# A change to a kernel

A Trainium2 kernel in raw Bass. Each change is traced through the code before it is run; then its result is given, and at the end why.

## The inputs

From the reference program:

~~~python
kernel_name = 'mk_adaln_attn_ffn_d1_seqx_r8_a3d344'
~~~

The reference program's inputs, by name, type and shape:

~~~text
x: float32 [4, 256, 256]
fside_BxSxS_0: float32 [4, 256, 256]
cond_512: float32 [4, 64]
L0_cond_w: float32 [256]
L0_cond_u: float32 [256]
L0_attn_in_proj_w: float32 [256, 1160]
L0_attn_conv_weight: float32 [4, 512]
L0_attn_conv_bias: float32 [512]
L0_attn_A_log: float32 [8]
L0_attn_dt_bias: float32 [8]
L0_attn_D_param: float32 [8]
L0_attn_norm_scale: float32 [512]
L0_attn_out_proj_w: float32 [512, 256]
L0_cond2_w: float32 [256]
L0_cond2_u: float32 [256]
L0_ffn_w1: float32 [1024, 256]
L0_ffn_b1: float32 [1024]
L0_ffn_ln_g: float32 [1024]
L0_ffn_ln_b: float32 [1024]
L0_ffn_w2: float32 [256, 1024]
L0_ffn_b2: float32 [256]
~~~

## The kernel

This version passes the check below. Parts that the changes do not touch are left out, as marked.

~~~python
import math
from contextlib import ExitStack
import numpy as np
import concourse.bass as bass
from concourse import mybir
F32 = mybir.dt.float32
BF16 = mybir.dt.bfloat16
ALU = mybir.AluOpType
ACT = mybir.ActivationFunctionType
AX_X = mybir.AxisListType.X
P = 128
ROUND = 12582912.0
# ... lines 13 to 20 left out
def build(nc, x, xT, kT, cond, prm, hprm, in_w, out_w, w1, w2, b1, ln_g, ln_b, b2, out):
    B, T, C = x.shape
    TE = cond.shape[1]
    NH = hprm.shape[1]
    DI = out_w.shape[0]
    HD = DI // NH
    NS = (in_w.shape[1] - 2 * DI - NH) // 2
    NI = w1.shape[2]
    CT = C // P
    TT = T // P
    FT = DI // P
    IT = NI // P
    NT = B * TT
    TAPS = (prm.shape[1] - 4 * CT - 2 * FT) // FT
    PAD = TAPS - 1
    Z0, X0, B0, C0, DT0 = 0, DI, 2 * DI, 2 * DI + NS, 2 * DI + 2 * NS
    HG = 512 // P
    assert CT == 2 and TT == 2 and C == 256 and DI == 512 and NS == 64 and NI == 1024
    TS = T + 1
# ... lines 40 to 44 left out
    with ExitStack() as ctx:
        def sb(name, shape, dt=F32):
            return ctx.enter_context(nc.sbuf_tensor(name, shape, dt))
        def sem(name):
            return ctx.enter_context(nc.semaphore(name))
        banks = ctx.enter_context(nc.psum_tensor("banks", [P, 8, 512], F32))
        X = [banks[:, 0, :], banks[:, 1, :]]
        TB = banks[:, 2, :]
        SB = banks[:, 3, :]
        LB = [banks[:, 4, :], banks[:, 5, :]]
        LL = banks[:, 4:6, :]
        OB = [SB, TB]
        def decay_banks(b, c):
            return banks[:, 0:2, :] if b == B - 1 and c == 1 else LL
        def h_bank(i, g):
            return TB if i < 2 else X[g] if i % 2 == 0 else LB[g]
        YB = [banks[:, 6, :], banks[:, 7, :]]
        YT = [YB[1], SB]
        ident = sb("ident", [P, P])
        ones = sb("ones", [P, P])
        tri = sb("tri", [P, P])
        late = sb("late", [P, P])
        starts = sb("starts", [P, CT, T])
# ... lines 68 to 80 left out
        heads = sb("heads", [P, 3, NH])
        expa = sb("expa", [P, NH])
        inw = sb("inw", [P, CT, in_w.shape[1]])
        outw = sb("outw", [P, FT, C])
# ... lines 85 to 89 left out
        w2T = sb("w2T", [P, IT, C], BF16)
        lnbb = sb("lnbb", [P, NI])
        b2b = sb("b2b", [P, C])
        mhalf = sb("mhalf", [P, 2 * CT * B])
        vT = sb("vT", [P, B, CT * T])
        xcT = sb("xcT", [P, B, CT * T])
        b1b = vT[:, 0:2].rearrange("p b f -> p (b f)")
        lngb = xcT[:, 0:2].rearrange("p b f -> p (b f)")
        xn = sb("xn", [P, B, TT, C])
        xb2 = xn[:].rearrange("p b a c -> p (b a) c")
        E = sb("E", [P, 2, 2, CT, TS])
        own = sb("own", [P, 2, 2, 2, CT * T])
        D = sb("D", [P, 2, L + 1])
        Fs = sb("Fs", [P, 2, L])
        Ys = sb("Ys", [P, 2, L])
        nd = sb("nd", [P, 2, 2, CT * T])
        rd = Ys[:, 0, 0:2 * CT * T].rearrange("p (w t) -> p w t", w=2)
        tn = Fs[:, 0, 0:2 * CT * T].rearrange("p (w t) -> p w t", w=2)
        rn = rd
# ... lines 109 to 118 stand in the diff
        dtl = sb("dtl", [P, TT, NH])
        dtp = sb("dtp", [P, TT, NH])
        la = sb("la", [P, 2, TT, NH])
        grow = sb("grow", [P, 2, NH])
        cv = sb("cv", [P, FT, T])
        vv = sb("vv", [P, 2, TT, DI])
        dv = sb("dv", [P, TT, DI])
# ... lines 126 to 133 stand in the diff
        yss = sb("yss", [P, TT])
        ymv = sb("ymv", [P, TT])
        yr = sb("yr", [P, TT])
        yzT = sb("yzT", [P, TT, FT, P])
        x2 = sb("x2", [P, TT, C])
        h0 = sb("h0", [P, TT, C])
        hss = sb("hss", [P, TT])
        hmv = sb("hmv", [P, TT])
# ... lines 142 to 147 left out
        q1T = sb("q1T", [P, CT, B * T], BF16)
        U = E[:].rearrange("p b k c t -> p (b k c t)")[:, 0:2 * NI].rearrange("p (i f) -> p i f", i=2)
        Ef = own[:].rearrange("p b w k t -> p (b w k t)").rearrange("p (n i f) -> p n i f", n=2, i=2)
# ... lines 151 to 169 left out
        ot = sb("ot", [P, 2, C])
# ... lines 171 to 183 left out
        expa_ok, outw_ok = sem("expa_ok"), sem("outw_ok")
        wabs_ok, wsum_ps, wmean_ok = sem("wabs_ok"), sem("wsum_ps"), sem("wmean_ok")
        wrnd_ok, wclip_ok, wT_ok = sem("wrnd_ok"), sem("wclip_ok"), sem("wT_ok")
        e_ok, emin_ok, ev_ok = sem("e_ok"), sem("emin_ok"), sem("ev_ok")
        own_ok, omin_ok, ownv_ok = sem("own_ok"), sem("omin_ok"), sem("ownv_ok")
        gap1_ok, gap_ok, gapr_ok, turn_ok = sem("gap1_ok"), sem("gap_ok"), sem("gapr_ok"), sem("turn_ok")
        D_ok, Dt_ok = sem("D_ok"), sem("Dt_ok")
        fs_ok, ys_ok, nd_ok = sem("fs_ok"), sem("ys_ok"), sem("nd_ok")
# ... lines 192 to 209 stand in the diff
        skip_ok = sem("skip_ok")
        yss_ok, ymv_ok, yr_ok, yz_ok, yzT_ps, yzT_ok = (sem(n) for n in (
            "yss_ok", "ymv_ok", "yr_ok", "yz_ok", "yzT_ps", "yzT_ok"))
        o_ps, x2_ok, xb2_ok = sem("o_ps"), sem("x2_ok"), sem("xb2_ok")
        hth_ok, h0_ok, hss_ok, hmv_ok, hr_ok = (sem(n) for n in ("hth_ok", "h0_ok", "hss_ok", "hmv_ok", "hr_ok"))
        hfl_ok, hmx_ok, hm_ok = sem("hfl_ok"), sem("hmx_ok"), sem("hm_ok")
        hq_ok, q1_ok, q1_ps, q1T_ok = sem("hq_ok"), sem("q1_ok"), sem("q1_ps"), sem("q1T_ok")
        h_ps, U_ok, TH_ok, S_ok, G_ok = (sem(n) for n in ("h_ps", "U_ok", "TH_ok", "S_ok", "G_ok"))
# ... lines 218 to 224 left out
        LAST = B - 1
# ... lines 226 to 229 left out
        def own_e(b):
            return own[:, b % 2, :, 0, :]
        def halves(bank):
            return bank.rearrange("p (a n) -> p a n", a=2)
        def by_head(ap):
            return ap.rearrange("p (h d) -> p h d", h=NH)
        block = ctx.enter_context(nc.Block())
        @block.sync
        def _(sp):
# ... lines 239 to 244 left out
            def load_x(b):
                load(xn[:, b], x[b].rearrange("(a p) c -> p a c", p=P), x_in[b])
            load_k(0)
            load_xT(0)
            load(inw[:], in_w.rearrange("(a p) c -> p a c", p=P), inw_in)
# ... lines 250 to 259 left out
            load(b2b[:], b2.unsqueeze(0).broadcast_to([P, C]), b2_in)
            load(lnbb[:], ln_b.unsqueeze(0).broadcast_to([P, NI]), ln_in)
# ... lines 262 to 264 left out
            load(b1b, b1.unsqueeze(0).broadcast_to([P, NI]), ln_in)
            sp.wait_ge(th_ok, 2)
            load(lngb, ln_g.unsqueeze(0).broadcast_to([P, NI]), ln_in)
# ... lines 268 to 273 left out
        def _(pool):
# ... lines 275 to 281 left out
            pool.memset(tri[:], 1.0).then_inc(c_pool, 1)
            pool.memset(late[:], 1.0).then_inc(c_pool, 1)
            pool.wait_ge(c_pool, 4)
            pool.affine_select(out=tri[:], in_=tri[:], compare_op=ALU.is_ge, fill=0.0, base=0,
                               pattern=[[1, P]], channel_multiplier=-1).then_inc(mask_ok, 1)
            pool.affine_select(out=late[:], in_=late[:], compare_op=ALU.is_gt, fill=0.0, base=0,
                               pattern=[[-1, P]], channel_multiplier=1).then_inc(mask_ok, 1)
            def turn_decay():
# ... lines 290 to 295 left out
                for w in range(2):
                    last = pool.tensor_scalar(d_rows(w)[:, :, :, T], turn_d[:, w, :, 0].unsqueeze(1).broadcast_to(
                        [P, 2, CT]), 1.0, None, ALU.mult)
                last.then_inc(Dt_ok, 1)
            def times_v(b):
# ... lines 301 to 303 left out
                pool.tensor_tensor(E[:, b % 2, 1, :, 0:T], E[:, b % 2, 0, :, 0:T],
                                   vT[:, b].rearrange("p (c t) -> p c t", c=CT), ALU.mult).then_inc(ev_ok, 1)
            def own_times_v(b):
# ... lines 307 to 309 left out
                pool.tensor_tensor(own[:, b % 2, :, 1, :], own_e(b),
                                   vT[:, b].unsqueeze(1).broadcast_to([P, 2, CT * T]), ALU.mult)\
# ... lines 312 to 315 left out
            def log_decays(b, c):
# ... lines 317 to 319 left out
                pool.tensor_tensor(dec[:, c], tri[:].unsqueeze(1).broadcast_to([P, NH, P]),
                                   la[:, b % 2, c, :].unsqueeze(2).broadcast_to([P, NH, P]), ALU.mult)\
                    .then_inc(lt_ok, 1)
            def skip_term(b, c):
# ... lines 324 to 328 left out
                    pool.wait_ge(skip_ok, b)
                pool.tensor_tensor(by_head(dv[:, c]), by_head(vv[:, b % 2, c]),
                                   heads[:, 2, :].unsqueeze(2).broadcast_to([P, NH, HD]), ALU.mult).then_inc(dv_ok, 1)
            def add_skip(b):
                pool.wait_ge(ty_ok, b + 1)
                pool.wait_ge(dv_ok, TT * (b + 1))
                pool.tensor_tensor(yy[:, 1], yy[:, 1], dv[:, 1], ALU.add).then_inc(skip_ok, 1)
            def state_values(b):
# ... lines 337 to 343 stand in the diff
                pool.tensor_scalar(mv, src, scale, eps, ALU.mult, ALU.add).then_inc(mid, 1)
                pool.wait_ge(mid, k)
                pool.tensor_tensor(r, mv, mhalf[:, 0:n], ALU.pow).then_inc(done, 1)
            def norm_y(b, c):
# ... lines 348 to 354 stand in the diff
                rsqrt(hmv[:], hr[:], TT, hss[:], hmv_ok, hr_ok, b + 1, 1.0 / C, EPS)
                if b >= 1:
                    pool.wait_ge(hm_ok, b)
                pool.wait_ge(hr_ok, b + 1)
                for c in range(TT):
                    s = slice(c, c + 1)
                    last = pool.tensor_scalar(hfl[:, s], hmv[:, s], SCALE_FLOOR, hr[:, s], ALU.mult, ALU.mult)
                last.then_inc(hfl_ok, 1)
            def quantise_h(b):
                pool.wait_ge(hq_ok, b + 1)
                pool.wait_ge(hss_ok, b + 1)
                for c in range(TT):
                    last = pool.tensor_scalar(h0[:, c], h0[:, c], hq[:, c:c + 1], ROUND, ALU.mult, ALU.add)
                last.then_inc(q1_ok, 1)
            def residual_bias(b):
                if b == 0:
                    pool.wait_ge(b2_in, 16)
                pool.wait_ge(x2_ok, b + 1)
                pool.tensor_tensor(xb2[:, TT * b:TT * b + TT, :], x2[:],
                                   b2b[:].unsqueeze(1).broadcast_to([P, TT, C]), ALU.add).then_inc(xb2_ok, 1)
# ... lines 375 to 377 left out
            def ffn_bias(i):
                pool.wait_ge(Yr_ok, i + 1)
                pool.wait_ge(ln_in, 48)
                pool.tensor_tensor(y_row(i), y_row(i), lnbb[:], ALU.add).then_inc(Y_ok, 1)
            def ffn_step(k):
                if 1 <= k <= NT:
                    ffn_deviation(k - 1)
                if 2 <= k <= NT + 1:
                    i = k - 2
                    pool.wait_ge(qss_ok, i + 1)
                    s = slice(i, i + 1)
# ... lines 389 to 398 left out
                if 2 <= k <= NT:
# ... lines 400 to 403 left out
                    pool.tensor_scalar(Q2[:, i % 2], y_row(i), qq[:, i:i + 1], ROUND, ALU.mult, ALU.add)\
# ... lines 405 to 411 left out
            for b in range(-1, B):
                now, proj, wkv = b >= 0, b + 1 <= LAST, b + 2 <= LAST
                if b >= 1:
                    norm_h(b - 1)
                if now and wkv:
# ... lines 417 to 420 left out
                if now:
                    norm_y(b, 0)
                    add_skip(b)
                if now and proj:
# ... lines 425 to 428 left out
                if now:
# ... lines 430 to 459 left out
        def _(act):
            act.dma_start(cols[:], prm).then_inc(cols_in, 16)
            act.dma_start(condb[:], cond.unsqueeze(0).broadcast_to([P, B, TE])).then_inc(cond_in, 16)
            act.dma_start(heads[:], hprm.unsqueeze(0).broadcast_to([P, 3, NH])).then_inc(heads_in, 16)
            def wkv_exp(b):
# ... lines 465 to 467 left out
                act.activation(E[:, b % 2, 0, :, 0:T], vT[:, b].rearrange("p (c t) -> p c t", c=CT),
                               ACT.Exp).then_inc(e_ok, 1)
            def wkv_own(b):
                if b >= 2:
                    act.wait_ge(nd_ok, 2 * (b - 1))
                for w in range(2):
                    for ct in range(CT):
                        r = R_U1 + w * CT + ct
                        s = slice(ct * T, (ct + 1) * T)
                        last = act.activation(own_e(b)[:, w, s], vT[:, b, s], ACT.Exp, bias=cols[:, r:r + 1])
                last.then_inc(own_ok, 1)
            def make_D(b):
                act.wait_ge(ys_ok, 2 * b)
                for w in range(2):
                    for ct in range(CT):
                        last = act.activation(d_rows(w)[:, :, ct, 0:T], starts[:], ACT.Copy,
                                              scale=decay[:, w, ct, b:b + 1])
                last.then_inc(D_ok, 1)
                for w in range(2):
                    last = act.activation(d_rows(w)[:, :, :, T], turn_d[:, w, :, b].unsqueeze(1).broadcast_to(
                        [P, 2, CT]), ACT.Copy)
                last.then_inc(Dt_ok, 1)
            def recip_seed(b, w0, w1):
# ... lines 491 to 495 left out
                act.activation(seed, den, ACT.Relu, bias=-DEN_FLOOR).then_inc(rl_ok, 1)
                act.wait_ge(rl_ok, n)
                act.activation(seed, seed, ACT.Ln, bias=DEN_FLOOR).then_inc(ln_ok, 1)
                act.wait_ge(ln_ok, n)
                act.activation(seed, seed, ACT.Exp, scale=-1.0).then_inc(rd_ok, 1)
            def gate_x(b):
                act.wait_ge(xT_in[b], 16)
                if b >= 1:
                    act.wait_ge(u_ok, b)
                act.activation(th[:], xcT[:, b], ACT.Tanh, scale=0.5).then_inc(th_ok, 1)
            def ratio2(b):
                act.wait_ge(r2_ps, b + 1)
                if b >= 3:
                    act.wait_ge(h0_ok, b - 2)
                act.activation(R2[:, b % 3].rearrange("p a c -> p (a c)"), TB, ACT.Copy, scale=fout[:, b:b + 1])\
                    .then_inc(r2_ok, 1)
            def features(b):
# ... lines 513 to 530 stand in the diff
                    act.wait_ge(cvT_ps, TT * b)
                for j in range(2):
                    ft = 2 * i + j
                    w, cb = R_CV + (TAPS - 1) * FT + ft, R_CB + ft
                    last = act.activation(cv[:, ft, :], X[i][:, j * T:(j + 1) * T], ACT.Identity,
                                          bias=cols[:, cb:cb + 1], scale=cols[:, w:w + 1])
                last.then_inc(cv0_ok, 1)
            def softplus_log(b):
                act.wait_ge(dtx_ok, b + 1)
                act.activation(dta[:], dtx[:], ACT.Abs).then_inc(dta_ok, 1)
                act.wait_ge(dta_ok, b + 1)
                act.activation(dty[:], dta[:], ACT.Exp, scale=-1.0).then_inc(dte_ok, 1)
# ... lines 543 to 545 left out
                act.activation(dtl[:], dty[:], ACT.Ln, bias=1.0).then_inc(dtl_ok, 1)
            def silu_z(b, c):
                act.wait_ge(z_ps, TT * b + c + 1)
                if b >= 2:
                    act.wait_ge(yz_ok, TT * (b - 2) + c + 1)
                act.activation(zs[:, b % 2, c], LB[c], ACT.Silu).then_inc(zs_ok, 1)
            def silu_conv(b, c):
                act.wait_ge(cvT_ps, TT * b + c + 1)
                if b >= 2:
                    act.wait_ge(y_ps, TT * (b - 2) + c + 1)
                    act.wait_ge(dv_ok, TT * (b - 2) + c + 1)
                    act.wait_ge(vs_ok, b - 1)
                act.activation(vv[:, b % 2, c], X[c], ACT.Silu).then_inc(vv_ok, 1)
            def growths(b):
                act.wait_ge(sc_ps, b + 1)
# ... lines 561 to 578 stand in the diff
                if b >= 1:
                    act.wait_ge(ymv_ok, n - TT + 1)
                    act.wait_ge(hss_ok, b)
                act.activation(junk[:, c * DI:(c + 1) * DI], YT[c], ACT.Square,
                               accum_out=yss[:, c:c + 1]).then_inc(yss_ok, 1)
            def turned_y(b, c):
                act.wait_ge(yzT_ps, TT * b + c + 1)
                if b >= 1:
                    act.wait_ge(o_ps, b)
                act.activation(yzT[:, c].rearrange("p a t -> p (a t)"), YT[c], ACT.Copy).then_inc(yzT_ok, 1)
            def gate_h(b):
                act.wait_ge(x2_ok, b + 1)
                if b >= 1:
                    act.wait_ge(q1_ps, b)
                act.activation(h0[:], x2[:], ACT.Tanh, scale=0.5).then_inc(hth_ok, 1)
            def square_h(b):
# ... lines 595 to 598 left out
                for c in range(TT):
                    last = act.activation(junk[:, c * C:(c + 1) * C], h0[:, c], ACT.Square, accum_out=hss[:, c:c + 1])
                last.then_inc(hss_ok, 1)
            def turned_q1(b):
                act.wait_ge(q1_ps, b + 1)
                act.activation(q1T[:, :, b * T:(b + 1) * T], halves(TB), ACT.Identity, bias=-ROUND).then_inc(q1T_ok, 1)
            wkv_exp(0)
            act.wait_ge(cols_in, 16)
            act.activation(ew[:], cols[:, 0:2 * CT], ACT.Exp).then_inc(ew_ok, 1)
            act.wait_ge(ew_ok, 1)
            act.activation(eew[:], ew[:], ACT.Exp, scale=-1.0).then_inc(ew_ok, 1)
            act.wait_ge(dve_cst, 2)
            act.activation(ctanh[:], csum[:], ACT.Tanh, scale=0.5).then_inc(ct_ok, 1)
# ... lines 612 to 617 left out
            spare = dec[:].rearrange("p c h s -> p (c h s)")
# ... lines 619 to 626 left out
            act.activation(expa[:], heads[:, 0, :], ACT.Exp).then_inc(expa_ok, 1)
            act.wait_ge(wmean_ok, 2)
            for i in range(2):
                act.activation(wn[:, i], wn[:, i], ACT.Identity, bias=ROUND, scale=wrec[:, i:i + 1])\
                    .then_inc(wrnd_ok, 1)
            def weight_done(i):
                act.wait_ge(wclip_ok, i + 1)
                dst = (w1T, w2T)[i][:].rearrange("p a n -> p (a n)")
                act.activation(dst, wn[:, i], ACT.Identity, bias=-ROUND).then_inc(wT_ok, 1)
            def ffn_tanh(i):
# ... lines 637 to 639 left out
                act.activation(TH, U[:, i % 2], ACT.Tanh, scale=0.5).then_inc(TH_ok, 1)
            def ffn_gelu(i):
# ... lines 642 to 644 left out
                act.activation(G[:, i % 2], U[:, i % 2], ACT.Gelu, scale=0.5, accum_out=gsum[:, i:i + 1])\
                    .then_inc(G_ok, 1)
            def ffn_var(i):
# ... lines 648 to 650 left out
                act.activation(junk2[:], G[:, i % 2], ACT.Square, bias=nmu[:, i:i + 1], accum_out=gvar[:, i:i + 1])\
                    .then_inc(gvar_ok, 1)
            def ffn_scale(i):
                act.wait_ge(Wg_ok, i + 1)
                act.wait_ge(grs_ok, i + 1)
                act.activation(y_row(i), y_row(i), ACT.Copy, scale=grs[:, i:i + 1]).then_inc(Yr_ok, 1)
# ... lines 657 to 660 left out
            def ffn_turned(i, g):
# ... lines 662 to 664 left out
                act.activation(q2T[:, i % 2, 4 * g:4 * g + 4, :].rearrange("p a t -> p (a t)"), YB[g],
                               ACT.Identity, bias=-ROUND).then_inc(q2T_ok, 1)
# ... lines 667 to 681 left out
                if 0 <= k < NT:
                    ffn_gelu(k)
                if k == 2:
                    square_h(LAST)
                if k + 1 < NT:
                    ffn_tanh(k + 1)
            for b in range(-1, B):
                now, proj, wkv = b >= 0, b + 1 <= LAST, b + 2 <= LAST
# ... lines 690 to 697 stand in the diff
                    softplus_log(b + 1)
                    act.preload_act_table_set("silu_and_others" if wkv else "gelu_and_others")
                if now:
                    square_y(b, 0)
                if proj:
                    conv_last_tap(b + 1, 0)
                    conv_last_tap(b + 1, 1)
                if b == LAST - 1:
                    ffn_tanh(0)
                if b == LAST:
                    ffn_var(0)
                if now:
                    square_y(b, 1)
                if b == LAST:
                    ffn_scale(0)
                    ffn_gelu(1)
                if now:
                    turned_y(b, 0)
# ... lines 716 to 733 left out
                    silu_z(b + 1, 1)
                if now and b != LAST - 1:
                    turned_y(b, 1)
                if b == LAST:
                    ffn_step(2)
                if b + 3 <= LAST:
                    make_D(b + 3)
                if proj:
# ... lines 742 to 747 stand in the diff
                    decays(b + 1, 0)
                if b == LAST - 1:
                    decays(b + 1, 1)
                if now and b < LAST:
                    gate_h(b)
                if b + 3 <= LAST:
                    wkv_own(b + 3)
                if b == LAST - 1:
# ... lines 756 to 762 left out
        def _(dve):
# ... lines 764 to 766 left out
            dve.memset(E[:, :, :, :, T:], 0.0).then_inc(dve_cst, 1)
            dve.wait_ge(cond_in, 16)
            dve.reduce_sum(csum[:], condb[:], AX_X).then_inc(dve_cst, 1)
            def wkv_min(b):
                dve.wait_ge(e_ok, b + 1)
                e = E[:, b % 2, 0, :, 0:T]
# ... lines 773 to 776 left out
            def forward(b, w):
# ... lines 778 to 784 left out
                dve.tensor_tensor_scan(Fs[:, w], D[:, w, 0:L], E[:, b % 2].rearrange("p k c t -> p (k c t)"), 0.0,
                                       ALU.mult, ALU.add).then_inc(fs_ok, 1)
            def backward(b, w):
                dve.wait_ge(fs_ok, 2 * b + w + 1)
                dve.tensor_tensor_scan(Ys[:, w][:, ::-1], D[:, w, 1:L + 1][:, ::-1], Fs[:, w][:, ::-1], 0.0,
                                       ALU.mult, ALU.add).then_inc(ys_ok, 1)
            def add_own(b, w):
# ... lines 792 to 795 left out
                for ct in range(CT):
                    s = slice(ct * T, (ct + 1) * T)
                    y = Ys[:, w].rearrange("p (k c t) -> p k c t", k=2, c=CT)[:, :, ct, 0:T]
                    last = dve.scalar_tensor_tensor(nd[:, :, w, s], y, gap[:, w, ct, b:b + 1], own[:, b % 2, w, :, s],
                                                    ALU.mult, ALU.add)
# ... lines 801 to 818 left out
            def gated(b):
# ... lines 820 to 823 left out
                dve.scalar_tensor_tensor(uT[:, b % 2].rearrange("p c t -> p (c t)"), th[:], 1.0, nd[:, 1, 0], ALU.add,
# ... lines 825 to 827 left out
            dve.tensor_scalar(fdec[:], ctanh[:], 0.25, 0.75, ALU.mult, ALU.add).then_inc(dve_cst, 1)
            dve.tensor_scalar(fout[:], ctanh[:], -0.05, -0.45, ALU.mult, ALU.add)
# ... lines 830 to 837 left out
            dve.tensor_scalar(gap1[:], decay[:], -1.0, 1.0, ALU.mult, ALU.add).then_inc(gap1_ok, 1)
            dve.wait_ge(gap1_ok, 1)
            dve.scalar_tensor_tensor(gap[:].rearrange("p w c b -> p (w c b)"),
                                     decay[:].rearrange("p w c b -> p (w c b)"), 1.0,
                                     gap1[:].rearrange("p w c b -> p (w c b)"), ALU.add, ALU.mult).then_inc(gap_ok, 1)
# ... lines 843 to 845 left out
            for w in range(2):
                for ct in range(CT):
                    last = dve.tensor_scalar(d_rows(w)[:, :, ct, 0:T], starts[:], decay[:, w, ct, 0:1], None, ALU.mult)
# ... lines 849 to 861 left out
            dve.wait_ge(wsum_ps, 1)
            dve.tensor_scalar(wmean[:], SB[:, 0:2], 1.0 / (NI * C), SCALE_FLOOR, ALU.mult, ALU.max)\
                .then_inc(wmean_ok, 1)
            dve.wait_ge(wmean_ok, 1)
            dve.reciprocal(wrec[:], wmean[:]).then_inc(wmean_ok, 1)
            recip(0, 1, 2)
            def clip_weights(i):
                dve.wait_ge(wrnd_ok, i + 1)
# ... lines 870 to 882 stand in the diff
                    back, j = n // 2 + 1, n % 2
                    ft = 2 * i + j
                    w = R_CV + (PAD - back) * FT + ft
                    if n >= 2:
                        dve.wait_ge(tap_ok, 2 * PAD * (2 * b + i) + n - 1)
                    dve.scalar_tensor_tensor(cv[:, ft, back:], X[i][:, j * T:(j + 1) * T - back], cols[:, w:w + 1],
# ... lines 889 to 901 stand in the diff
                dve.scalar_tensor_tensor(dtp[:], dtx[:], 0.0, dtl[:], ALU.max, ALU.add).then_inc(dtp_ok, 1)
                if b >= 2:
                    dve.wait_ge(ll_ps, TT * (b - 1))
                dve.wait_ge(dtp_ok, b + 1)
                dve.scalar_tensor_tensor(la[:, b % 2], dtp[:], -1.0, expa[:].unsqueeze(1).broadcast_to([P, TT, NH]),
                                         ALU.mult, ALU.mult).then_inc(la_ok, 1)
# ... lines 908 to 919 stand in the diff
                if b >= 1:
                    dve.wait_ge(yzT_ps, TT * b)
                dve.tensor_tensor(by_head(yy[:, 1]), by_head(YB[0]), grow[:, 1, :].unsqueeze(2).broadcast_to(
# ... lines 923 to 943 stand in the diff
                dve.scalar_tensor_tensor(h0[:].rearrange("p a c -> p (a c)"), h0[:].rearrange("p a c -> p (a c)"),
                                         1.0, R2[:, b % 3].rearrange("p a c -> p (a c)"), ALU.add,
                                         ALU.mult).then_inc(h0_ok, 1)
            def ffn_in_max(b):
                dve.wait_ge(h0_ok, b + 1)
                dve.tensor_reduce(hmx[:], h0[:], AX_X, ALU.max, apply_absolute_value=True).then_inc(hmx_ok, 1)
            def ffn_in_scale(b):
                dve.wait_ge(hmx_ok, b + 1)
                dve.wait_ge(hfl_ok, b + 1)
                for c in range(TT):
                    s = slice(c, c + 1)
# ... lines 955 to 961 left out
            def ffn_u(i, g):
# ... lines 963 to 967 left out
                half = slice(g * 512, (g + 1) * 512)
                dve.scalar_tensor_tensor(U[:, i % 2, half], h_bank(i, g), al1[:, i:i + 1], b1b[:, half],
                                         ALU.mult, ALU.add).then_inc(U_ok, 1)
            def ffn_silu(i):
                dve.wait_ge(TH_ok, i + 1)
                dve.scalar_tensor_tensor(U[:, i % 2], TH, 1.0, U[:, i % 2], ALU.add, ALU.mult).then_inc(S_ok, 1)
# ... lines 974 to 976 left out
            def ffn_center(i):
# ... lines 978 to 982 left out
                dve.scalar_tensor_tensor(y_row(i), G[:, i % 2], nmu[:, i:i + 1], lngb, ALU.add, ALU.mult)\
# ... lines 984 to 988 left out
            def ffn_scale(i):
                s = slice(i, i + 1)
# ... lines 991 to 997 left out
            def ffn_bias(i):
                dve.wait_ge(Yr_ok, i + 1)
                dve.wait_ge(Y_ok, i)
                dve.tensor_tensor(y_row(i), y_row(i), lnbb[:], ALU.add).then_inc(Y_ok, 1)
            def ffn_round(i):
# ... lines 1003 to 1006 left out
                dve.tensor_scalar(Q2[:, i % 2], y_row(i), qq[:, i:i + 1], ROUND, ALU.mult, ALU.add)\
                    .then_inc(Q2_ok, 1)
            def ffn_out(i):
# ... lines 1010 to 1014 left out
                dve.scalar_tensor_tensor(ot[:, i % 2], OB[i % 2][:, 0:C], al2[:, i:i + 1], xb2[:, i], ALU.mult,
                                         ALU.add).then_inc(ot_ok, 1)
# ... lines 1017 to 1037 left out
            for b in range(-1, B):
                now, proj, wkv = b >= 0, b + 1 <= LAST, b + 2 <= LAST
                if now:
                    mask_scores(b)
                    attend(b, 0)
                if now and wkv:
                    wkv_min(b + 2)
                if now:
                    attend(b, 1)
                if now and wkv:
                    own_min(b + 2)
                if b >= 1:
                    ffn_in(b - 1)
                    ffn_in_max(b - 1)
                if b == -1:
                    clip_weights(0)
                    clip_weights(1)
                if proj:
                    features(b + 1)
                    softplus_in(b + 1)
                if b == LAST - 1:
                    ffn_u(0, 0)
                if wkv:
                    forward(b + 2, 0)
                    forward(b + 2, 1)
                if b >= 1:
                    ffn_in_scale(b - 1)
                if now:
                    y_scale(b)
                if proj:
                    softplus_out(b + 1)
                if wkv:
                    backward(b + 2, 0)
                    backward(b + 2, 1)
                    add_own(b + 2, 0)
                    add_own(b + 2, 1)
                if b == LAST - 1:
                    ffn_u(0, 1)
                if b == LAST:
                    ffn_step(1)
                if now:
                    norm_gate(b, 0)
                if proj:
                    conv_taps(b + 1, 0)
                if b == LAST - 1:
                    ffn_silu(0)
                if proj:
                    conv_taps(b + 1, 1)
                if now:
                    norm_gate(b, 1)
                if b == LAST:
                    ffn_step(2)
                if b == LAST - 1:
                    ffn_u(1, 0)
                    ffn_u(1, 1)
                if wkv:
                    recip(b + 2, 0, 2)
                    ratio(b + 2)
                    gated(b + 2)
                if now and b < LAST:
# ... lines 1098 to 1105 left out
        def _(pe):
            def turn(dst, src, n=P):
                return pe.transpose(dst, src, ident[0:n, 0:n])
            def mm(dst, lhsT, rhs, start, stop):
                return pe.matmul(dst, lhsT, rhs, start=start, stop=stop)
            def turn_4(dst, srcs):
                for i, src in enumerate(srcs):
                    last = turn(dst[:, i * P:(i + 1) * P], src)
                return last
            def r2_turns(b):
# ... lines 1116 to 1120 left out
                turn_4(TB, [nd[:, 1, 1, ct * T + a * P:ct * T + (a + 1) * P] for a in range(TT) for ct in range(CT)])\
# ... lines 1122 to 1125 left out
                if b >= 1:
                    pe.wait_ge(q1T_ok, b)
                if b >= LAST - 2:
                    pe.wait_ge(U_ok, 2 if b == LAST - 2 else 4)
                turn_4(TB, [h0[:, c, ct * P:(ct + 1) * P] for ct in range(CT) for c in range(TT)])\
                    .then_inc(q1_ps, 1)
            def features(b):
                u = uT[:, b % 2]
# ... lines 1134 to 1158 stand in the diff
                            last = mm(X[i][:, j * T:(j + 1) * T], inw[:, k, f:f + P], uT[:, b % 2, k, :], k == 0,
                                      k == CT - 1)
                    last.then_inc(xp_ps, 1)
            def gate_in(b):
                for c in range(TT):
                    if b >= 1:
                        pe.wait_ge(dex_ok, TT * b)
                    for k in range(CT):
                        last = mm(LB[c], uT[:, b % 2, k, c * P:(c + 1) * P], inw[:, k, Z0:Z0 + DI], k == 0,
                                  k == CT - 1)
                    last.then_inc(z_ps, 1)
            def conv_turns(b):
                pe.wait_ge(tap_ok, 4 * PAD * (b + 1))
                for c in range(TT):
                    turn_4(X[c], [cv[:, ft, c * P:(c + 1) * P] for ft in range(FT)]).then_inc(cvT_ps, 1)
            def scores(b):
                pe.wait_ge(bcf_ok, b + 1)
# ... lines 1176 to 1186 stand in the diff
                    pe.wait_ge(zs_ok, TT * (b + 1))
                elif b < LAST:
                    pe.wait_ge(dex_ok, TT * b + 1)
                else:
                    pe.wait_ge(vv_ok, TT * (b + 1))
                for g in range(NH // HG):
                    heads_g = dec[:, c, g * HG:(g + 1) * HG, :].rearrange("p h s -> p (h s)")
                    last = mm(decay_banks(b, c)[:, g], late[:], heads_g, True, True)
                last.then_inc(ll_ps, 1)
            def within(b, c):
                dst = YT[c]
# ... lines 1198 to 1201 left out
                if c == 1:
                    pe.wait_ge(scm_ok, b + 1)
                    pe.wait_ge(grow_ok, b + 1)
                elif b >= 1:
                    pe.wait_ge(yzT_ok, TT * (b - 1) + 1)
                if c == 0:
                    mm(dst, ident[:], dv[:, 0], True, False)
                for h in range(NH):
                    last = mm(dst[:, h * HD:(h + 1) * HD], dec[:, c, h, :], vv[:, b % 2, c, h * HD:(h + 1) * HD],
                              c == 1 and h == 0, c == 0 and h == NH - 1)
                if c == 1:
# ... lines 1213 to 1227 stand in the diff
            def project(b):
                if b == 0:
                    pe.wait_ge(outw_ok, 1)
                pe.wait_ge(ty_ok, b + 1)
                for c in range(TT):
                    pe.wait_ge(yzT_ok, TT * b + c + 1)
                    for ft in range(FT):
                        last = mm(YB[0][:, c * C:(c + 1) * C], yzT[:, c, ft, :], outw[:, ft, :], ft == 0,
# ... lines 1236 to 1240 left out
            mm(SB[:, 0:2], ones[:], wabs[:], True, True).then_inc(wsum_ps, 1)
            pe.wait_ge(inw_in, 16)
            def ffn_up(i, g):
# ... lines 1244 to 1255 left out
                for k in range(CT):
                    last = mm(h_bank(i, g), q1T[:, k, i * P:(i + 1) * P], w1T[:, k, g * 512:(g + 1) * 512], k == 0,
                              k == CT - 1)
                last.then_inc(h_ps, 1)
            def ffn_turns(i):
                pe.wait_ge(Q2_ok, i + 1)
                for g in range(2):
                    if i >= 1:
                        pe.wait_ge(q2T_ok, 2 * (i - 1) + g + 1)
                    else:
                        pe.wait_ge(x2_ok, B)
                    turn_4(YB[g], [Q2[:, i % 2, (4 * g + k) * P:(4 * g + k + 1) * P] for k in range(4)])\
                        .then_inc(q2_ps, 1)
            def ffn_down(i):
                if i >= 2:
                    pe.wait_ge(ot_ok, i - 1)
                for k in range(IT):
                    if k % 4 == 0:
                        pe.wait_ge(q2T_ok, 2 * i + k // 4 + 1)
                    last = mm(OB[i % 2][:, 0:C], q2T[:, i % 2, k, :], w2T[:, k, :], k == 0, k == IT - 1)
# ... lines 1276 to 1281 left out
                    ffn_turns(k - 3)
                if k == 4:
                    ffn_up(k + 2, 0)
                    ffn_up(k + 2, 1)
                if 3 <= k <= NT + 2:
                    ffn_down(k - 3)
            for b in range(-1, B):
                now, proj, wkv = b >= 0, b + 1 <= LAST, b + 2 <= LAST
# ... lines 1290 to 1297 stand in the diff
                    within(b, 0)
                if now:
                    between(b)
                if b == LAST:
                    ffn_step(0)
                if b == LAST - 1:
                    ffn_up(0, 1)
                if proj:
                    conv_in(b + 1)
                if now:
# ... lines 1308 to 1310 left out
                if now:
# ... lines 1312 to 1320 left out
                if now:
# ... lines 1322 to 1324 left out
                if now:
# ... lines 1326 to 1335 left out
def lay_out(inputs):
# ... lines 1337 to 1339 left out
    def weight(w):
        n, c = w.shape
        return w.T.reshape(c // P, P, n).transpose(1, 0, 2)
    def columns(v):
        return v.reshape(-1, P).T
# ... lines 1345 to 1368 left out
~~~

## The check

Each version is built for the chip and then run in the instruction-level simulator with its race detector on. The run must end, and the outputs must be finite and agree with the reference within bounds. A version can fail by a data race, a semaphore race, a deadlock, NaN or inf, wrong values, a read of memory that it has not written, or a refusal by the build. The simulator fills memory that was never written with NaN and refuses most reads of bytes that still belong to an earlier tile.

## Change 1, to the kernel above

~~~diff
--- before.py
+++ after.py
@@ -109,10 +109,8 @@
         th = sb("th", [P, CT * T])
         uT = sb("uT", [P, 2, CT, T])
         R2 = sb("R2", [P, 3, TT, C])
-        bce = sb("bce", [NS, 2 * T])
-        bcf = sb("bcf", [NS, 2, 2 * T])
-        bte = sb("bte", [P, NS])
-        sm = sb("sm", [P, 2, TT * NH + NS])
+        bcr = sb("bcr", [P, T])
+        bcf = sb("bcf", [NS, 2, 2, T])
         dtx = sb("dtx", [P, TT, NH])
         dta = sb("dta", [P, TT, NH])
         dty = sb("dty", [P, TT, NH])
@@ -126,8 +124,7 @@
         vs = sb("vs", [P, DI])
         zs = sb("zs", [P, 2, TT, DI])
         dec = sb("dec", [P, TT, NH, P])
-        scm = sb("scm", [P, TT, P])
-        st = sb("st", [NS, DI])
+        sc01 = sb("sc01", [P, P])
         yy = sb("yy", [P, TT, DI])
         junk = sb("junk", [P, NI], BF16)
         junk2 = sb("junk2", [P, NI], BF16)
@@ -192,18 +189,17 @@
         rl_ok, ln_ok, rd_ok, tn_ok, rn_ok = (sem(n) for n in ("rl_ok", "ln_ok", "rd_ok", "tn_ok", "rn_ok"))
         rat_ok, rat2_ok = sem("rat_ok"), sem("rat2_ok")
         th_ok, u_ok, r2_ps, r2_ok = sem("th_ok"), sem("u_ok"), sem("r2_ps"), sem("r2_ok")
-        bc_ps, sm_ps = sem("bc_ps"), sem("sm_ps")
-        bce_ok, bcx_ok, sm_ok, bte_ok = sem("bce_ok"), sem("bcx_ok"), sem("sm_ok"), sem("bte_ok")
-        bcf_ok, btf_ok = sem("bcf_ok"), sem("btf_ok")
+        bc_ps, dt_ps = sem("bc_ps"), sem("dt_ps")
+        bcr_ok, bce_ok, bcf_ok = sem("bcr_ok"), sem("bce_ok"), sem("bcf_ok")
         dtx_ok, dta_ok, dte_ok, dtl_ok, dtp_ok, la_ok = (sem(n) for n in (
             "dtx_ok", "dta_ok", "dte_ok", "dtl_ok", "dtp_ok", "la_ok"))
         xp_ps, cv0_ok, z_ps, zs_ok, cvT_ps, vv_ok = (sem(n) for n in (
             "xp_ps", "cv0_ok", "z_ps", "zs_ok", "cvT_ps", "vv_ok"))
         tap_ok = sem("tap_ok")
         lt_ok, ll_ps, dex_ok, att_ok = (sem(n) for n in ("lt_ok", "ll_ps", "dex_ok", "att_ok"))
-        sc_ps, grow_ok, scm_ok = sem("sc_ps"), sem("grow_ok"), sem("scm_ok")
+        sc_ps, grow_ok, scm_ok, s01_ok = sem("sc_ps"), sem("grow_ok"), sem("scm_ok"), sem("s01_ok")
         dv_ok = sem("dv_ok")
-        vs_ok, st_ps, st_ok = sem("vs_ok"), sem("st_ps"), sem("st_ok")
+        vs_ok = sem("vs_ok")
         y_ps = sem("y_ps")
         yi_ps = sem("yi_ps")
         ty_ok = sem("ty_ok")
@@ -337,7 +333,7 @@
                 pool.wait_ge(grow_ok, b + 1)
                 pool.wait_ge(vv_ok, TT * b + 1)
                 if b >= 1:
-                    pool.wait_ge(st_ps, b)
+                    pool.wait_ge(yi_ps, b)
                 pool.tensor_tensor(by_head(vs[:]), by_head(vv[:, b % 2, 0]),
                                    grow[:, 0, :].unsqueeze(2).broadcast_to([P, NH, HD]), ALU.mult).then_inc(vs_ok, 1)
             def rsqrt(mv, r, n, src, mid, done, k, scale, eps):
@@ -348,7 +344,7 @@
                 n = TT * b + c
                 pool.wait_ge(yss_ok, n + 1)
                 if b >= 1:
-                    pool.wait_ge(yz_ok, n - TT + 1)
+                    pool.wait_ge(x2_ok, b)
                 rsqrt(ymv[:, c:c + 1], yr[:, c:c + 1], 1, yss[:, c:c + 1], ymv_ok, yr_ok, n + 1, 1.0 / DI, RMS_EPS)
             def norm_h(b):
                 pool.wait_ge(hss_ok, b + 1)
@@ -513,18 +509,9 @@
                 act.wait_ge(bc_ps, b + 1)
                 if b >= 1:
                     act.wait_ge(bcf_ok, b)
-                    act.wait_ge(btf_ok, b)
-                act.activation(bce[:], X[0][0:NS, :], ACT.Exp).then_inc(bce_ok, 1)
-                if b >= 2:
-                    act.wait_ge(yi_ps, b - 1)
-                    act.wait_ge(st_ps, b - 1)
-                    act.wait_ge(dtx_ok, b - 1)
-                act.activation(bcf[:, b % 2], X[0][0:NS, :], ACT.Identity, bias=1.0).then_inc(bcx_ok, 1)
-                act.wait_ge(sm_ps, b + 1)
-                act.activation(bte[:], X[1][:, TT * NH:TT * NH + NS], ACT.Exp).then_inc(bte_ok, 1)
-                act.activation(sm[:, b % 2, 0:TT * NH], X[1][:, 0:TT * NH], ACT.Copy)
-                act.activation(sm[:, b % 2, TT * NH:], X[1][:, TT * NH:TT * NH + NS], ACT.Identity, bias=1.0)\
-                    .then_inc(sm_ok, 1)
+                act.activation(bcr[:], X[0][:, 0:T], ACT.Relu, scale=-1.0).then_inc(bcr_ok, 1)
+                act.wait_ge(bcr_ok, b + 1)
+                act.activation(bcr[:], bcr[:], ACT.Exp, scale=-1.0).then_inc(bce_ok, 1)
             def conv_last_tap(b, i):
                 act.wait_ge(xp_ps, 2 * b + i + 1)
                 if b >= 1:
@@ -561,18 +548,18 @@
                 if b >= 1:
                     act.wait_ge(vs_ok, b)
                     act.wait_ge(ty_ok, b)
-                act.activation(grow[:].rearrange("p a h -> p (a h)"), SB[:, TT * P:TT * P + 2 * NH], ACT.Exp)\
+                act.activation(grow[:].rearrange("p a h -> p (a h)"), SB[:, 3 * P:3 * P + 2 * NH], ACT.Exp)\
                     .then_inc(grow_ok, 1)
             def decays(b, c):
                 act.wait_ge(ll_ps, TT * b + c + 1)
                 act.activation(dec[:, c].rearrange("p h s -> p (h s)"),
                                decay_banks(b, c).rearrange("p k s -> p (k s)"), ACT.Exp)\
                     .then_inc(dex_ok, 1)
-            def state(b):
-                act.wait_ge(st_ps, b + 1)
+            def cross_scores(b):
+                act.wait_ge(sc_ps, b + 1)
                 if b >= 1:
                     act.wait_ge(yi_ps, b)
-                act.activation(st[:], YB[0][0:NS, :], ACT.Copy).then_inc(st_ok, 1)
+                act.activation(sc01[:], SB[:, TT * P:(TT + 1) * P], ACT.Copy).then_inc(s01_ok, 1)
             def square_y(b, c):
                 n = TT * b + c
                 act.wait_ge(y_ps, n + 1)
@@ -690,8 +677,6 @@
                 if proj:
                     features(b + 1)
                     ratio2(b + 1)
-                if now:
-                    state(b)
                 if b >= 1:
                     square_h(b - 1)
                 if proj:
@@ -742,6 +727,7 @@
                     silu_conv(b + 1, 0)
                     silu_conv(b + 1, 1)
                     growths(b + 1)
+                    cross_scores(b + 1)
                 if b + 3 <= LAST:
                     wkv_exp(b + 3)
                 if proj:
@@ -870,13 +856,13 @@
                 dve.tensor_scalar(wn[:, i], wn[:, i], ROUND + 1.0, ROUND - 1.0, ALU.min, ALU.max).then_inc(wclip_ok, 1)
             def features(b):
                 dve.wait_ge(bce_ok, b + 1)
-                dve.wait_ge(bcx_ok, b + 1)
-                dve.scalar_tensor_tensor(bcf[:, b % 2], bce[:], 1.0, bcf[:, b % 2], ALU.min, ALU.max)\
-                    .then_inc(bcf_ok, 1)
-                dve.wait_ge(bte_ok, b + 1)
-                dve.wait_ge(sm_ok, b + 1)
-                bt = sm[:, b % 2, TT * NH:]
-                dve.scalar_tensor_tensor(bt, bte[:], 1.0, bt, ALU.min, ALU.max).then_inc(btf_ok, 1)
+                if b >= 2:
+                    dve.wait_ge(yi_ps, b - 1)
+                for i in range(2):
+                    part = slice(i * NS, (i + 1) * NS)
+                    last = dve.scalar_tensor_tensor(bcf[:, b % 2, i], X[0][part, 0:T], 0.0, bcr[part, :], ALU.max,
+                                                    ALU.add)
+                last.then_inc(bcf_ok, 1)
             def conv_taps(b, i):
                 dve.wait_ge(cv0_ok, 2 * b + i + 1)
                 for n in range(2 * PAD):
@@ -889,13 +875,13 @@
                                              cv[:, ft, back:], ALU.mult, ALU.add).then_inc(tap_ok, 1)
             def softplus_in(b):
                 bias = heads[:, 1, :].unsqueeze(1).broadcast_to([P, TT, NH])
-                logit = sm[:, b % 2, 0:TT * NH].rearrange("p (a h) -> p a h", a=TT)
+                logit = X[0][:, T:T + TT * NH].rearrange("p (a h) -> p a h", a=TT)
                 if b == 0:
                     dve.wait_ge(heads_in, 16)
                     dve.wait_ge(expa_ok, 1)
                 else:
                     dve.wait_ge(dtp_ok, b)
-                dve.wait_ge(sm_ok, b + 1)
+                dve.wait_ge(dt_ps, b + 1)
                 dve.tensor_tensor(dtx[:], logit, bias, ALU.add).then_inc(dtx_ok, 1)
             def softplus_out(b):
                 dve.wait_ge(dtl_ok, b + 1)
@@ -908,12 +894,13 @@
             def mask_scores(b):
                 dve.wait_ge(sc_ps, b + 1)
                 dve.wait_ge(grow_ok, b + 1)
-                dve.tensor_tensor(scm[:], SB[:, 0:TT * P].rearrange("p (c s) -> p c s", c=TT),
-                                  tri[:].unsqueeze(1).broadcast_to([P, TT, P]), ALU.mult).then_inc(scm_ok, 1)
+                dve.wait_ge(s01_ok, b + 1)
+                own = SB[:, 0:TT * P].rearrange("p (c s) -> p c s", c=TT)
+                dve.tensor_tensor(own, own, tri[:].unsqueeze(1).broadcast_to([P, TT, P]), ALU.mult).then_inc(scm_ok, 1)
             def attend(b, c):
                 dve.wait_ge(scm_ok, b + 1)
                 dve.wait_ge(dex_ok, TT * b + c + 1)
-                dve.tensor_tensor(dec[:, c], dec[:, c], scm[:, c].unsqueeze(1).broadcast_to([P, NH, P]), ALU.mult)\
+                dve.tensor_tensor(dec[:, c], dec[:, c], SB[:, c * P:(c + 1) * P].unsqueeze(1).broadcast_to([P, NH, P]), ALU.mult)\
                     .then_inc(att_ok, 1)
             def y_scale(b):
                 dve.wait_ge(yi_ps, b + 1)
@@ -923,21 +910,22 @@
                     [P, NH, HD]), ALU.mult).then_inc(ty_ok, 1)
             def norm_gate(b, c):
                 n = TT * b + c
-                dve.wait_ge(yr_ok, n + 1)
                 dve.wait_ge(yss_ok, n + 1)
                 dve.wait_ge(zs_ok, n + 1)
                 if b >= 1:
                     dve.wait_ge(yzT_ps, TT * (b - 1) + c + 1)
-                dve.scalar_tensor_tensor(yy[:, c], YT[c], yr[:, c:c + 1], zs[:, b % 2, c],
-                                         ALU.mult, ALU.mult)\
-                    .then_inc(yz_ok, 1)
+                dve.tensor_tensor(yy[:, c], YT[c], zs[:, b % 2, c], ALU.mult).then_inc(yz_ok, 1)
             def residual(b):
                 dve.wait_ge(o_ps, b + 1)
                 dve.wait_ge(x_in[b], 16)
                 if b >= 1:
                     dve.wait_ge(xb2_ok, b)
                     dve.wait_ge(hth_ok, b)
-                dve.tensor_tensor(x2[:], halves(YB[0]), xn[:, b], ALU.add).then_inc(x2_ok, 1)
+                dve.wait_ge(yr_ok, TT * (b + 1))
+                for c in range(TT):
+                    last = dve.scalar_tensor_tensor(x2[:, c], YB[0][:, c * C:(c + 1) * C], yr[:, c:c + 1],
+                                                    xn[:, b, c], ALU.mult, ALU.add)
+                last.then_inc(x2_ok, 1)
             def ffn_in(b):
                 dve.wait_ge(hth_ok, b + 1)
                 dve.wait_ge(r2_ok, b + 1)
@@ -1134,25 +1122,19 @@
                 pe.wait_ge(u_ok, b + 1)
                 if b >= 1:
                     pe.wait_ge(vv_ok, TT * b)
-                for i, f in enumerate((B0, C0)):
-                    for k in range(CT):
-                        last = mm(X[0][0:NS, i * T:(i + 1) * T], inw[:, k, f:f + NS], u[:, k, :], k == 0, k == CT - 1)
+                for k in range(CT):
+                    last = mm(X[0][:, 0:T], inw[:, k, B0:B0 + 2 * NS], u[:, k, :], k == 0, k == CT - 1)
                 last.then_inc(bc_ps, 1)
                 for c in range(TT):
                     for k in range(CT):
-                        mm(X[1][:, c * NH:(c + 1) * NH], u[:, k, c * P:(c + 1) * P], inw[:, k, DT0:DT0 + NH], k == 0,
-                           k == CT - 1)
-                for k in range(CT):
-                    last = mm(X[1][:, TT * NH:TT * NH + NS], u[:, k, 0:P], inw[:, k, B0:B0 + NS], k == 0, k == CT - 1)
-                last.then_inc(sm_ps, 1)
+                        last = mm(X[0][:, T + c * NH:T + (c + 1) * NH], u[:, k, c * P:(c + 1) * P],
+                                  inw[:, k, DT0:DT0 + NH], k == 0, k == CT - 1)
+                last.then_inc(dt_ps, 1)
             def conv_in(b):
-                for i in range(2):
+                for i in (1, 0):
                     if i == 0:
-                        pe.wait_ge(bcx_ok, b + 1)
-                        pe.wait_ge(bce_ok, b + 1)
-                    else:
-                        pe.wait_ge(sm_ok, b + 1)
-                        pe.wait_ge(bte_ok, b + 1)
+                        pe.wait_ge(bcf_ok, b + 1)
+                        pe.wait_ge(dtx_ok, b + 1)
                     for j in range(2):
                         for k in range(CT):
                             f = X0 + (2 * i + j) * P
@@ -1176,11 +1158,11 @@
                 pe.wait_ge(la_ok, b + 1)
                 if b >= 1:
                     pe.wait_ge(yzT_ok, TT * b)
-                for c in range(TT):
-                    mm(SB[:, c * P:(c + 1) * P], bcf[:, b % 2, c * P:(c + 1) * P],
-                       bcf[:, b % 2, T + c * P:T + (c + 1) * P], True, True)
-                mm(SB[:, TT * P:TT * P + NH], late[:], la[:, b % 2, 0, :], True, True)
-                mm(SB[:, TT * P + NH:TT * P + 2 * NH], tri[:], la[:, b % 2, 1, :], True, True).then_inc(sc_ps, 1)
+                for i, (s, t) in enumerate(((0, 0), (1, 1), (0, 1))):
+                    mm(SB[:, i * P:(i + 1) * P], bcf[:, b % 2, 0, s * P:(s + 1) * P],
+                       bcf[:, b % 2, 1, t * P:(t + 1) * P], True, True)
+                mm(SB[:, 3 * P:3 * P + NH], late[:], la[:, b % 2, 0, :], True, True)
+                mm(SB[:, 3 * P + NH:3 * P + 2 * NH], tri[:], la[:, b % 2, 1, :], True, True).then_inc(sc_ps, 1)
             def log_decays(b, c):
                 pe.wait_ge(lt_ok, TT * b + c + 1)
                 if c == 0:
@@ -1213,15 +1195,12 @@
                     pe.wait_ge(skip_ok, b + 1)
                     last = mm(dst, ident[:], yy[:, 1], False, True)
                 last.then_inc(y_ps, 1)
-            def state(b):
+            def between(b):
                 pe.wait_ge(vs_ok, b + 1)
-                pe.wait_ge(btf_ok, b + 1)
+                pe.wait_ge(s01_ok, b + 1)
                 if b >= 1:
                     pe.wait_ge(x2_ok, b)
-                mm(YB[0][0:NS, :], sm[:, b % 2, TT * NH:], vs[:], True, True).then_inc(st_ps, 1)
-            def between(b):
-                pe.wait_ge(st_ok, b + 1)
-                mm(YB[0], bcf[:, b % 2, T + P:T + 2 * P], st[:], True, True).then_inc(yi_ps, 1)
+                mm(YB[0], sc01[:], vs[:], True, True).then_inc(yi_ps, 1)
             def y_turns(b, c):
                 pe.wait_ge(yz_ok, TT * b + c + 1)
                 turn_4(YT[c], [yy[:, c, ft * P:(ft + 1) * P] for ft in range(FT)]).then_inc(yzT_ps, 1)
@@ -1290,8 +1269,6 @@
                 if proj:
                     features(b + 1)
                     r2_turns(b + 1)
-                if now:
-                    state(b)
                 if b == LAST - 1:
                     ffn_up(0, 0)
                 if now:
~~~

### Trace

1. The diff, in order:
- Buffers: `bce`, `bte`, `sm`, `scm`, `st` go. `bcr` [128, 256] and `sc01` [128, 128] come in; `bcf` becomes [64, 2, 2, 256].
- Semaphores: `sm_ps`, `bcx_ok`, `sm_ok`, `bte_ok`, `btf_ok`, `st_ps`, `st_ok` go. `dt_ps`, `bcr_ok`, `s01_ok` come in.
- Pool: `state_values` waits `yi_ps`; `norm_y` waits `x2_ok`.
- ACT `features`: Relu from `X[0][:, 0:T]`, then Exp in place in `bcr`.
- ACT `growths` reads `SB` columns 3P on; `state` becomes `cross_scores`.
- DVE `features`: two instructions over partition halves of `X[0]` and `bcr`.
- DVE `softplus_in` reads the logit from `X[0]` columns T on.
- DVE `mask_scores` works in place in `SB`; `attend` reads `SB`.
- DVE `norm_gate` drops `yr`; `residual` applies it.
- PE `features`: both groups go to bank 0. `conv_in` runs `for i in (1, 0)` with other waits.
- PE `scores`: three blocks; `state` goes; `between` uses `sc01` and `vs`.

2. Feature formula. Before: max(min(exp x, 1), x + 1). Now `bcr` = exp(-relu(-x)) and the result is max(x, 0) + `bcr`. For x = 2 both give 3; for x = -1 both give exp(-1). The values agree.

3. DVE operands in `features`: for i = 1, `X[0][part, 0:T]` and `bcr[part, :]` both start at partition 64, and the output starts at partition 0. One tensor input is PSUM and one SBUF, which respects the Trainium skill's PSUM page limit of one PSUM tensor input per VectorE instruction. The column order B0 then C0 is contiguous (C0 = B0 + NS), so B lands on rows 0-63 and C on 64-127. Legal and correctly indexed.

4. `bcr` lifetime: ACT writes it after `bcf_ok >= b`, and Exp waits `bcr_ok >= b + 1`. DVE reads after `bce_ok >= b + 1`. `bcf[:, b % 2]` is overwritten after `yi_ps >= b - 1`; `between(b-2)` waited `s01_ok`, hence `sc_ps`, so the old scores had finished reading. Ordered.

5. Bank 0 during PE `features`: does anything separate ACT's read from the dt matmuls? PE issues `mm(X[0][:, 0:T], ...)` twice, then `last.then_inc(bc_ps, 1)`. With no wait it continues to `mm(X[0][:, T + c * NH:...` for c = 0, 1 and k = 0, 1. ACT passes `act.wait_ge(bc_ps, b + 1)` and runs Relu on `X[0][:, 0:T]`. At b = 0, `bc_ps` = 1 releases ACT while four matmuls into bank 0, all 128 partitions, are still to run. The columns are disjoint (0-255 against 256 on), but the bank and quadrants are the same. The Trainium skill's PSUM page says a TensorE write with a ScalarE read there raises a collision even at disjoint columns. Previously the dt group sat in `X[1]`, so this conflict is new.

6. Accumulation bits in bank 0: the bc group is finished before the dt `start` clears the bits, and each dt group closes before the next. Data stay in place. No wrong sums.

7. `conv_in` order. The loop is `for i in (1, 0)`, and `last.then_inc(xp_ps, 1)` stands inside the i loop. For b = 0: the i = 1 group writes `X[1]` and makes `xp_ps` 1; the i = 0 group waits `bcf_ok`, `dtx_ok`, writes `X[0]` and makes it 2. Does the reader follow that order? ACT's `conv_last_tap(b, i)` is unchanged: `act.wait_ge(xp_ps, 2 * b + i + 1)`, then it reads `X[i]`, called with 0 first. For i = 0 at b = 0 it waits for 1, which the `X[1]` group supplies.

8. Could another ACT wait cover it? Before that call ACT runs `softplus_log(b + 1)`, which waits `dtx_ok`. That is an input to the i = 0 group, not its completion. The remaining wait in `conv_last_tap`, `cvT_ps >= TT * b`, concerns the previous batch. So ACT may read `X[0][:, 0:T]` while PE is writing it, or while it still holds the B/C values. At a middle trip b = 2 the wait is 5, again met by the `X[1]` group, with `X[0]` pending until 6. At the last trip it is 2B - 1, with the same result. This is an unordered read and write of bank 0 on every trip. `conv_taps(b, 0)` follows through `cv0_ok`, which inherits the early release: its reads of `X[0]` are not ordered after the write either.

9. The i = 1 write of `X[1]` has lost its waits. Its earlier readers end with `silu_conv`, covered by `pe.wait_ge(vv_ok, TT * b)` in `features`. Nothing writes `sm` values there any more. Closed.

10. `SB`: scores take columns 0-383 and growth sums 384 + 2·NH; with two groups of HG = 4 heads NH is 8, ending at 400, inside 512. ACT reads it in `growths` and `cross_scores`; DVE `mask_scores` waits `grow_ok` and `s01_ok`. `attend` is on DVE and waits `scm_ok`. Whether `within(b, 1)` waits `att_ok` before writing `SB` stands in lines left out; this stays open and is not needed.

11. `between`: `sc01[s, t]` is the score of source chunk 0 with target chunk 1, and its transpose times `vs` equals the old C·(Bᵀ·vs). `sc01` is overwritten after `yi_ps >= b`, and so is `vs`. Sound.

12. Normalisation: the per-token `yr` commutes with the projection. `residual` waits `yr_ok >= TT * (b + 1)`, and Pool rewrites `yr` after `x2_ok >= b`. Sound.

13. Weighing. No missing increment was found that would block a wait, and the arithmetic rewrites hold. Two orderings fail: the bank 0 collision of step 5, met first at b = 0, and the `xp_ps` count of steps 7 and 8, which leaves `X[0]` reads unordered with PE's writes on every trip. Wrong values could follow, but the race detector should stop first on an unordered PSUM access.

Verdict before the run: it fails with a data race (chance of passing: 3 in 100).

### Result

The version failed with a data race.

~~~text
PsumBankConflict: PSUM bank conflict (core 0): Activation READ(banks) and the earlier PE WRITE(banks) both use PSUM bank 0, partitions 0-31, and nothing orders them: the earlier instruction is PE instruction #7 and engine Activation is only synchronized with PE instructions through #3.
Prior Instruction I-1701 :  PE Matmult out=[dt.float32@banks_set+264:[[4096, 128], [1, 8]]] in=[dt.float32@inw_set+2312:[[2320, 128], [1, 8]], dt.float32@uT_set+384:[[1024, 128], [1, 128]]] start_tensor_calc=False stop_tensor_calc=True tile_size=(128, 128) tile_position=(0, 0)  update:S[dt_ps]++1
Current Instruction I-492 : ACT Activation wait:S[bc_ps]>=1 out=[dt.float32@bcr_set:[[256, 128], [1, 256]]] in=[dt.float32@banks_set:[[4096, 128], [1, 256]], 0, -1, 0] func=ActivationFunctionType.Relu  update:S[bcr_ok]++1
~~~

## Trying a fix

Step 5 found this: PE instruction #7, incrementing `dt_ps`, writes bank 0 from column 264; ACT's `Relu` read is synchronized only through #3 by `bc_ps` >= 1. ACT also needs `dt_ps`. Steps 7 and 8 found the related reversed `xp_ps` count; its wait needs mending too.

~~~diff
--- before.py
+++ after.py
@@ -508,4 +508,5 @@
             def features(b):
                 act.wait_ge(bc_ps, b + 1)
+                act.wait_ge(dt_ps, b + 1)
                 if b >= 1:
                     act.wait_ge(bcf_ok, b)
@@ -514,5 +515,5 @@
                 act.activation(bcr[:], bcr[:], ACT.Exp, scale=-1.0).then_inc(bce_ok, 1)
             def conv_last_tap(b, i):
-                act.wait_ge(xp_ps, 2 * b + i + 1)
+                act.wait_ge(xp_ps, 2 * b + 2 - i)
                 if b >= 1:
                     act.wait_ge(cvT_ps, TT * b)
~~~

`dt_ps` follows all bank 0 feature matmuls, and PE reaches it without waiting for ACT, so the new wait adds no cycle. For `i` = 0, `2 * b + 2` now covers the later `X[0]` group; `i` = 1 needs only the earlier `X[1]` group. `conv_taps` inherits this order through `cv0_ok`. The remaining risk is the in-place masking in `SB`: `within(b, 1)` likely waits for `att_ok` in left-out lines. Chance of passing: 85 in 100.

The patched version passed the check.

The run confirms the patch as a whole, in the simulator and not on a chip. It cures the fault: Relu now follows all bank 0 feature matmuls, giving up only their unsafe overlap; the `bc_ps` wait is now redundant. The `xp_ps` hunk was not tested alone. The forecast's "without waiting for ACT" is too broad: from b = 1 PE `features` waits `vv_ok`, but for the previous batch. Between the `bc_ps` and `dt_ps` increments PE waits for nothing, which is why the new wait closes no cycle. Its `att_ok` remark guessed at left-out lines.

## Why change 1 failed

The rule, from the message and the Trainium skill's PSUM page, is bank × quadrant, not address: disjoint columns need ordering too. Before change 1 the dt group wrote `X[1]`, bank 1, which protected the B/C read.

On a chip, the same page reports `PSUM_COLLISION` (status 1004) and mostly wrong read data when the two accesses overlap in time. Whether these short matmuls would overlap the Relu was not run.

The trace in hindsight. The verdict before the run was right. Step 5 decided it, with the instructions that the message shows. The result also bears out the eight heads inferred in step 10, through `[1, 8]`; whether `within(b, 1)` waits `att_ok` rests on left-out lines and is not settled. The second fault, steps 7 and 8, was not reached by the message, and the code supports it. No run met it alone, because the patched version mends both together. Step 4 left unsaid that DVE `features` also reads `X[0]` with no wait on the dt matmuls, so the "Two orderings fail" of step 13 leaves out this third one; in the patched version `bce_ok` carries that order, since Exp follows the Relu that waited for `dt_ps`.

To carry over. When a matmul group is moved into a PSUM bank that already holds another group's result, check that each access by another engine is ordered against every matmul into the same bank and quadrants, not just those into its own columns: either its wait covers the matmul, or the matmul waits for it. When the loop order of producers is reversed, recheck every wait count that indexes them.
